# A change to a kernel

A Trainium2 kernel in raw Bass. Each change is traced through the code before it is run; then its result is given, and at the end why.

## The inputs

From the reference program:

~~~python
kernel_name = 'mk_flamingo_gated_d1_seqx_r4_073d47'
~~~

The reference program's inputs, by name, type and shape:

~~~text
x: float32 [32, 128, 256]
ctx_1024: float32 [32, 128, 256]
g_xattn: float32 [1]
g_ffn: float32 [1]
L0_xattn_igate_w: float32 [8, 768]
L0_xattn_igate_b: float32 [8]
L0_xattn_fgate_w: float32 [8, 768]
L0_xattn_fgate_b: float32 [8]
L0_xattn_ln_scale: float32 [256]
L0_ffn_wg: float32 [256, 8]
L0_ffn_w1: float32 [8, 256, 1024]
L0_ffn_b1: float32 [8, 1024]
L0_ffn_w2: float32 [8, 1024, 256]
L0_ffn_b2: float32 [8, 256]
~~~

## The kernel

This version passes the check below. Parts that the changes do not touch are left out, as marked.

~~~python
from contextlib import ExitStack
import concourse.bass as bass
from concourse import mybir
F32 = mybir.dt.float32
F32R = mybir.dt.float32r
BF16 = mybir.dt.bfloat16
I32 = mybir.dt.int32
U32 = mybir.dt.uint32
ALU = mybir.AluOpType
ACT = mybir.ActivationFunctionType
AX_X = mybir.AxisListType.X
P = 128
LN_EPS = 1e-5
NORM_EPS = 1e-6
# ... lines 15 to 17 left out
def flamingo_block(nc, x, ctx_in, g_xattn, g_ffn, igate_w, igate_b, fgate_w, fgate_b, ln_scale,
                   wg, w1, b1, w2, b2, out):
    B, S, D = x.shape
    HEADS = igate_w.shape[0]
    DH = D // HEADS
    DC = D // P
    E, _, HID = w1.shape
    HC = HID // P
    TOP = 2
    N = B * S
    CAP = -(-TOP * N // E)
    assert out.shape[0] == N + CAP
    assert S == P and HEADS * DH == D and CAP % P == 0 and B % 16 == 0
    GB = 4
    GROUPS = B // GB
    GW = GB * S
# ... lines 34 to 37 left out
    VW = DH + 1
    VWIN = 3 * VW
    LPAD = 96
    SLOT_TILES = CAP // P
    W = E * SLOT_TILES
# ... lines 43 to 49 left out
    xn_dram = nc.dram_tensor("xn_scratch", [N, D + E], F32, kind="Internal").ap()
    x_rows = x.rearrange("b s d -> (b s) d")
    ctx_rows = ctx_in.rearrange("b s d -> (b s) d")
    with ExitStack() as keep:
        def sb(name, shape, dt=F32, stack=keep):
            return stack.enter_context(nc.sbuf_tensor(name, shape, dt))
        def sem(name):
            return keep.enter_context(nc.semaphore(name))
        ident = sb("ident", [P, P])
# ... lines 59 to 62 left out
        w_raw2 = sb("w_raw2", [P, HC, D])
        b1_rows = sb("b1_rows", [E * HC, P])
        b1_cols = sb("b1_cols", [P, E * HC])
        b2_all = sb("b2_all", [P, E, D])
        gx = sb("gx", [P, 2])
        tanh_g = sb("tanh_g", [P, 2])
        logits = sb("logits", [P, B, E])
# ... lines 70 to 82 left out
        qT = sb("qT", [P, DC, N], stack=att)
        kT = sb("kT", [P, DC, N], stack=att)
        cell = ExitStack()
        q_rows = sb("q_rows", [P, 2, GB, D], stack=cell)
# ... lines 87 to 90 left out
        gate_rows = sb("gate_rows", [2 * HEADS, 3 * D], stack=cell)
# ... lines 92 to 96 left out
        PW = PAIR_TILES * S
        ig_p = sb("ig_p", [P, PAIR_TILES, S], stack=cell)
        fg_p = sb("fg_p", [P, PAIR_TILES, S], stack=cell)
# ... lines 100 to 110 left out
        parts = sb("parts", [P, 2, PARTS, PW], BF16, stack=cell)
        ones_row = sb("ones_row", [P, S], stack=cell)
        zero_row = sb("zero_row", [P, S], stack=cell)
        nmT = sb("nmT", [P, B * HEADS], stack=cell)
        mask_bf = sb("mask_bf", [P, 4, S], BF16, stack=cell)
# ... lines 116 to 122 stand in the diff
        den = sb("den", [P, 2, HEADS], stack=cell)
        den2 = sb("den2", [P, 2, HEADS], stack=cell)
        rden = sb("rden", [P, 2, HEADS], stack=cell)
        hn = sb("hn", [P, 2, HEADS, DH], stack=cell)
        h_st = sb("h_st", [P, 2, 6], stack=cell)
# ... lines 128 to 130 left out
        h_sc = sb("h_sc", [P, 2, D], stack=cell)
        ls = sb("ls", [P, D], stack=cell)
        ls_t = sb("ls_t", [P, D], stack=cell)
# ... lines 134 to 138 left out
        xnT = sb("xnT", [P, DC, S], stack=cell)
        wg_sb = sb("wg_sb", [P, DC, E], stack=cell)
        wg_pad = sb("wg_pad", [P, DC, LPAD // E, E], stack=cell)
        gates_only = ExitStack()
        x_in = sb("x_in", [P, 2, GB, D], stack=gates_only)
        c_in = sb("c_in", [P, 2, GB, D], stack=gates_only)
        gates_only.close()
        x_c = sb("x_c", [P, 4, D], stack=cell)
        c_c = sb("c_c", [P, 4, D], stack=cell)
        x1 = sb("x1", [P, 4, D], stack=cell)
        xn = sb("xn", [P, 4, D], stack=cell)
# ... lines 150 to 173 left out
        before = rt("before", [P, TOP, E, B])
        after = rt("after", [P, E, B])
# ... lines 176 to 209 left out
        ps = keep.enter_context(nc.psum_tensor("ps", [P, 8, 512], F32))
# ... lines 211 to 230 left out
        gate_done = sem("gate_done")
# ... lines 232 to 239 left out
        const_v = sem("const_v")
        pe_ld = [sem("pe_ld0"), sem("pe_ld1")]
# ... lines 242 to 246 left out
        exp_done = sem("exp_done")
        cT_done = sem("cT_done")
        h_ps = sem("h_ps")
        p1_seq = sem("p1_seq")
# ... lines 251 to 262 left out
        xnT_done = sem("xnT_done")
        lg_ps = sem("lg_ps")
        lg_done = sem("lg_done")
        x1_st = [sem("x1_st0"), sem("x1_st1")]
        xn_st = [sem("xn_st0"), sem("xn_st1")]
        dump_st = sem("dump_st")
# ... lines 269 to 301 left out
        y_ps = sem("y_ps")
        yb_done = sem("yb_done")
        yw_done = sem("yw_done")
        six_done = sem("six_done")
        y_st = sem("y_st")
        MISC = 6
# ... lines 308 to 314 stand in the diff
        def last_use(m):
            return 3 if m >= 3 else m + HC - max(n for n in range(HC) if n % 3 == m)
        def live(step, n):
            return not isinstance(step, int) or 0 <= step < n
        block = keep.enter_context(nc.Block())
        @block.sync
        def _(sp):
            def load_group(g, k):
                if not isinstance(g, int) or g >= 2:
                    sp.wait_ge(kT_ps, 2 * (g - 1))
                    sp.sem_inc(waited, 1)
                sp.dma_start(c_in[:, k], ctx_rows[bass.ds(g * GW, GW)].rearrange("(b p) d -> p b d", p=P)).then_inc(c_ld[k], 16)
# ... lines 327 to 329 left out
                sp.dma_start(x_in[:, k], x_rows[bass.ds(g * GW, GW)].rearrange("(b p) d -> p b d", p=P)).then_inc(x_ld[k], 16)
# ... lines 331 to 337 left out
            sp.dma_start(ls[:], ln_scale.rearrange("(a d) -> a d", a=1).broadcast_to([P, D])).then_inc(misc_ld, 16)
            sp.dma_start(gx[:, 0:1], g_xattn.rearrange("(a d) -> a d", a=1).broadcast_to([P, 1])).then_inc(misc_ld, 16)
            sp.dma_start(gx[:, 1:2], g_ffn.rearrange("(a d) -> a d", a=1).broadcast_to([P, 1])).then_inc(misc_ld, 16)
            sp.dma_start(wg_sb[:], wg.rearrange("(c p) e -> p c e", p=P)).then_inc(misc_ld, 16)
            load_group(2, 0)
            load_group(3, 1)
            for g in range(4, GROUPS):
                load_group(g, g % 2)
# ... lines 346 to 352 stand in the diff
                    sp.wait_ge(gate_st[k], 16 * (t + 1) * GROUPS // (2 * PAIR_TILES))
                sp.dma_start(fg_p[:, t], pairs[t * BT:(t + 1) * BT, HEADS:2 * HEADS]).then_inc(pair_ld[t], 16)
                sp.dma_start(ig_p[:, t], pairs[t * BT:(t + 1) * BT, 0:HEADS]).then_inc(pair_ld[t], 16)
            def store_parts(t):
                ts = slice(t * S, (t + 1) * S)
                sp.wait_ge(sc_v[t], A_SPLIT)
                sp.dma_start(a_dram[t * BT:(t + 1) * BT].rearrange("b h j s -> (b h) j s"), parts[:, 0, :, ts]).then_inc(part_st[t], 16)
                sp.wait_ge(sc_v[t], M_SPLIT)
                sp.dma_start(m_dram[:, t * BT:(t + 1) * BT].rearrange("j b h s -> (b h) j s"), parts[:, 1, :, ts]).then_inc(part_st[t], 16)
            def load_qk(i, r):
                pair, t = 2 * i + r, r % 2
                if later(pair, 2):
# ... lines 365 to 373 stand in the diff
                sp.dma_start(z_lhs[PARTS:PARTS + KA, slots],
                             a_dram[bass.ds(2 * pair, 2)].rearrange("b h j s -> (h j) b s")).then_inc(pe_ld[t], 16)
                sp.dma_start(z_rhs[0:PARTS, slots],
                             m_dram[:, bass.ds(2 * pair, 2)].rearrange("j b h s -> j b (h s)")).then_inc(pe_ld[t], 16)
            def pair_rows(rows, pair):
                return rows[bass.ds(2 * pair * S, 2 * S)].rearrange("(b p) d -> p b d", p=P)
            def load_c(i, r):
                pair, t = 2 * i + r, r % 2
                if later(pair, 2):
                    sp.wait_ge(v_ready, 2 * pair - 2)
                sp.dma_start(c_c[:, 2 * t:2 * t + 2], pair_rows(ctx_rows, pair)).then_inc(cc_ld[t], 16)
            def load_x(i, r):
                pair, t = 2 * i + r, r % 2
                if later(pair, 2):
                    sp.wait_ge(x1_done, 2 * pair - 2)
                sp.dma_start(x_c[:, 2 * t:2 * t + 2], pair_rows(x_rows, pair)).then_inc(xc_ld[t], 16)
            def store_rows(i, r):
# ... lines 391 to 394 left out
                sp.dma_start(pair_rows(xn_dram, pair)[:, :, 0:D], xn[:, 2 * t:2 * t + 2]).then_inc(xn_st[t], 16)
            load_gates(0)
            sp.wait_ge(dump_st, 16)
# ... lines 398 to 403 left out
            sp.wait_ge(q_done, GB * GROUPS)
            sp.wait_ge(kT_ps, DC * GROUPS)
# ... lines 406 to 411 left out
            sp.wait_ge(qT_done, GROUPS)
            sp.wait_ge(kT_done, DC * GROUPS)
# ... lines 414 to 419 left out
            sp.dma_start(b2_all[:], b2.rearrange("(a e) d -> a e d", a=1).broadcast_to([P, E, D])).then_inc(w_ld, 16)
# ... lines 421 to 432 left out
            sp.dma_start(xn_dram[:, D:D + E].rearrange("(b p) e -> p b e", p=P), gw_all[:]).then_inc(gw_st, 16)
            with sp.Fori(1, E) as e:
# ... lines 435 to 437 left out
                sp.dma_start(w_raw1[:], w1[bass.ds(e, 1)].rearrange("e (c p) h -> p (e c) h", p=P)).then_inc(w_ld, 16)
                sp.wait_ge(w2h_done, e)
                sp.wait_ge(w2l_done, e)
                sp.dma_start(w_raw2[:], w2[bass.ds(e, 1)].rearrange("e (k p) d -> p (e k) d", p=P)).then_inc(w_ld, 16)
            sp.wait_ge(y_st, 16 * E * SLOT_TILES)
        @block.gpsimd
        def _(pool):
            nc.gpsimd.memset(ident[:], 0.0).then_inc(rt_c, 1)
# ... lines 446 to 450 left out
            def group_rstd(g, k):
# ... lines 452 to 457 left out
                nc.gpsimd.tensor_scalar(g_var[:], g_mv[:, k, :, 1], LN_EPS, None, ALU.add).then_inc(rstd_seq, 1)
# ... lines 459 to 466 left out
            nc.gpsimd.tensor_copy(ident_bf[:], ident[:]).then_inc(const_ready, 1)
# ... lines 468 to 471 left out
            nc.gpsimd.affine_select(out=mask_bf[:], in_=mask_bf[:], compare_op=ALU.is_ge, fill=MASKED, base=0,
                                    pattern=[[0, 4], [1, S]], channel_multiplier=-1).then_inc(const_ready, 1)
            nc.gpsimd.memset(z_lhs[0:PARTS], 1.0).then_inc(const_ready, 1)
            for g in range(2, 4):
                group_rstd(g, g % 2)
                for j in range(PARTS):
                    if (j < 2) == (g == 2):
                        pool.wait_ge(rt_c, 5 + j)
                        nc.gpsimd.affine_select(out=z_rhs[:, 0].rearrange("p (h s) -> p h s", h=HEADS),
                                                in_=z_rhs[:, 0].rearrange("p (h s) -> p h s", h=HEADS),
                                                compare_op=ALU.not_equal, fill=1.0, base=-(PARTS + j),
                                                pattern=[[-PARTS, HEADS], [0, S]], channel_multiplier=1).then_inc(rt_c, 1)
# ... lines 484 to 490 left out
            for e in range(E):
                nc.gpsimd.memset(rank[:, :, e:e + 1], float(E - e)).then_inc(rt_p, 1)
# ... lines 493 to 510 left out
            def row_rstd(i, r):
# ... lines 512 to 518 left out
                nc.gpsimd.tensor_scalar(x_var[:], x_mv[:, k, 1:2], LN_EPS, None, ALU.add).then_inc(x_pool, 1)
# ... lines 520 to 523 left out
                nc.gpsimd.tensor_scalar(x_bias[:, k], x_mv[:, k, 0:1], x_rstd[:, k], -1.0, ALU.mult, ALU.mult).then_inc(x_rs, 1)
# ... lines 525 to 536 left out
            pool.wait_ge(lg_done, B)
# ... lines 538 to 540 left out
            nc.gpsimd.tensor_copy(iota_rep[:], iota_bf[:].unsqueeze(1).broadcast_to([P, QK, P])).then_inc(rep_done, 1)
            for q in range(4):
                if q == 2:
                    pool.wait_ge(gw_v, 7)
                    nc.gpsimd.tensor_tensor(gval[:], probs[:], grec[:].unsqueeze(1).broadcast_to([P, TOP, B]), ALU.mult).then_inc(gw_p, 1)
                    pool.wait_ge(gw_p, 1)
                    nc.gpsimd.tensor_scalar(gw_t[:], gval[:], tanh_g[:, 1:2], None, ALU.mult).then_inc(gw_p, 1)
                    pool.wait_ge(gw_p, 2)
                    nc.gpsimd.tensor_tensor(gw_e[:].rearrange("p k b e -> p (k b) e"), chosen[:].rearrange("p k b e -> p (k b) e"),
                                            gw_t[:].rearrange("p k b -> p (k b)").unsqueeze(2).broadcast_to([P, KT, E]),
                                            ALU.mult).then_inc(gw_p, 1)
                    pool.wait_ge(gw_p, 3)
                    nc.gpsimd.tensor_tensor(gw_all[:], gw_e[:, 0], gw_e[:, 1], ALU.add).then_inc(gw_p, 1)
                pool.wait_ge(hot_v, q + 1)
                ks = slice(q * QK, (q + 1) * QK)
                nc.gpsimd.tensor_tensor(colval[:, ks, 0], colhot[:, ks], tile1[:, ks].unsqueeze(2).broadcast_to([P, QK, W]),
                                        ALU.mult).then_inc(cv_id, 1)
# ... lines 558 to 561 left out
            pool.wait_ge(dump_st, 16)
            def gather(u, k):
# ... lines 564 to 568 left out
                nc.gpsimd.tensor_copy(g_ix[:, k], gather_idx[:, bass.ds(u * UT, UT)]).then_inc(ix_done, 1)
                pool.wait_ge(ix_done, u + 1)
                pool.sem_inc(waited, 1)
                for j in range(UT):
                    nc.gpsimd.indirect_dma_start(xg[:, k, j], None, xn_dram,
                                                 bass.IndirectOffsetOnAxis(ap=g_ix[:, k, j:j + 1], axis=0)).then_inc(xg_ld[k], 16)
            def scatter(u, k):
# ... lines 576 to 578 left out
                nc.gpsimd.tensor_copy(s_ix[:, k], scatter_idx[:, bass.ds(u * UT, UT)]).then_inc(six_done, 1)
                pool.wait_ge(six_done, u + 1)
                for j in range(UT):
                    pool.wait_ge(yw_done, UT * u + j + 1)
                    pool.sem_inc(waited, 1)
                    nc.gpsimd.indirect_dma_start(out, bass.IndirectOffsetOnAxis(ap=s_ix[:, k, j:j + 1], axis=0),
                                                 y_w[:, k, j], None, compute_op=ALU.add).then_inc(y_st, 16)
# ... lines 586 to 599 left out
        def _(act):
            def copy_kT(g):
                for c in range(DC):
                    act.wait_ge(kT_ps, DC * g + c + 1)
                    nc.scalar.copy(kT[:, c, bass.ds(g * GW, GW)], ps[:, c, :]).then_inc(kT_done, 1)
            def copy_gates(g, k):
# ... lines 606 to 608 left out
                nc.scalar.activation(gates_sb[:, k], ps[0:2 * HEADS, 4, :], ACT.Identity, bias=gate_b[:, 0:1]).then_inc(gate_done, 1)
                act.wait_ge(gate_done, g + 1)
                act.dma_start(gates_dram[:, bass.ds(g * GW, GW)], gates_sb[:, k]).then_inc(gate_st[k], 16)
            def softplus(t):
                ts = slice(t * S, (t + 1) * S)
                act.wait_ge(sc_v[t], 1)
                nc.scalar.activation(fe[:, ts], fa[:, ts], ACT.Exp).then_inc(sc_a[t], 1)
                act.wait_ge(sc_a[t], 1)
                nc.scalar.activation(fl[:, ts], fe[:, ts], ACT.Ln, bias=1.0).then_inc(sc_a[t], 1)
            def exp_max(t):
                ts = slice(t * S, (t + 1) * S)
                act.wait_ge(sc_v[t], 7)
                nc.scalar.activation(nm[:, ts], msum[:, ts], ACT.Exp, scale=-1.0).then_inc(sc_a[t], 1)
            for g in range(GROUPS):
                copy_kT(g)
                if g == 0:
                    act.wait_ge(wT_done, 1)
                    nc.scalar.copy(gate_wT[:], ps[:, 5, 0:3 * DC * 2 * HEADS].rearrange("p (c g) -> p c g", g=2 * HEADS)).then_inc(wT_copied, 1)
                    nc.scalar.copy(b1_cols[:], ps[:, 6, 0:E * HC]).then_inc(wT_copied, 1)
                    act.wait_ge(misc_ld, 16 * MISC)
                    nc.scalar.activation(tanh_g[:], gx[:], ACT.Tanh).then_inc(tg_done, 1)
                if g == GROUPS - 1:
# ... lines 631 to 633 left out
                if g == 4:
                    act.wait_ge(rt_c, 8)
                    for k in range(1, 4):
                        nc.scalar.copy(z_rhs[:, k], z_rhs[:, 0]).then_inc(const_ready, 1)
            copy_gates(GROUPS - 2, 0)
            exp_max(0)
            copy_gates(GROUPS - 1, 1)
            def decays(i, r):
                b, k = 4 * i + r, r % 2
                if later(b, 2):
                    act.wait_ge(cT_done, b - 1)
                act.wait_ge(z_ps, b + 1)
                nc.scalar.activation(decay[:, k], ps[:, 0:2, :].rearrange("p a b -> p (a b)"), ACT.Exp).then_inc(exp_done, 1)
            def values(i, r):
                b, k = 4 * i + r, r % 2
                if later(b, 2):
                    act.wait_ge(h_ps, b - 1)
                act.wait_ge(cc_ld[r // 2 % 2], 16 * (i + r // 4) + 16)
                nc.scalar.copy(v_ext[:, k, 0:HEADS * VW].rearrange("p (h e) -> p h e", e=VW)[:, :, 0:DH],
                                      c_c[:, r % 4].rearrange("p (h e) -> p h e", e=DH)).then_inc(v_ready, 1)
            def norm_rows(i, r):
                b, k, t = 4 * i + r, r % 2, r % 4
                if later(b, 4):
                    act.wait_ge(xnT_ps, b - 3)
                    act.wait_ge(xn_st[t // 2], 16 * (i + r // 4))
                act.wait_ge(x_rs, b + 1)
                nc.scalar.activation(xn[:, t], x1[:, t], ACT.Identity, bias=x_bias[:, k, 0:1],
                                     scale=x_rstd[:, k, 0:1]).then_inc(xn_done, 1)
            def copy_xnT(i, r):
                b = 4 * i + r
                if later(b, 1):
                    act.wait_ge(lg_ps, b)
                act.wait_ge(xnT_ps, b + 1)
                nc.scalar.copy(xnT[:], ps[:, 6, 0:DC * S].rearrange("p (c s) -> p c s", s=S)).then_inc(xnT_done, 1)
            def copy_logits(i, r):
                b = 4 * i + r
                act.wait_ge(lg_ps, b + 1)
                nc.scalar.copy(logits[:, bass.ds(b, 1)].rearrange("p a e -> p (a e)"), ps[:, 7, 0:E]).then_inc(lg_done, 1)
            def act_step(i, r):
                for stage, lag in ((copy_xnT, 5), (decays, 0), (copy_logits, 5), (norm_rows, 4), (values, 0)):
                    if live(4 * i + r - lag, B):
                        stage(i, r - lag)
            for r in range(8):
                act_step(0, r)
                if r == 2:
                    softplus(1)
# ... lines 680 to 687 left out
            nc.scalar.activation(rexp[:], rz[:], ACT.Exp).then_inc(rt_a, 1)
            for q in range(4):
                ks = slice(q * QK, (q + 1) * QK)
                act.wait_ge(pos_v[q // 2], 5 + q // 2)
                nc.scalar.copy(row_rep[:, q], row_i[:, ks].unsqueeze(2).broadcast_to([P, QK, P])).then_inc(row_done, 1)
                act.wait_ge(hot_v, q + 1)
                nc.scalar.mul(colval[:, ks, 1], colhot[:, ks], part_f[:, 0:1]).then_inc(cv_w, 1)
            def split_w(i, r):
                e, k = 2 * i + r // 2, r // 2 % 2
                act.wait_ge(w_ld, 32 * e + 48)
                if later(e, 2):
                    act.wait_ge(g1_ps, 2 * HC * (e - 1))
                nc.scalar.copy(w1h[:, k], w_raw1[:]).then_inc(w1h_done, 1)
                if later(e, 2):
                    act.wait_ge(y_ps, 2 * 2 * (e - 1))
                nc.scalar.copy(w2h[:, k], w_raw2[:]).then_inc(w2h_done, 1)
            def keep_weights(i, r):
                u, k = 4 * i + r, r % 2
                act.wait_ge(xg_ld[k], 16 * UT * (2 * i + r // 2 + 1))
                if later(u, 4):
                    act.wait_ge(yw_done, UT * (u - 3))
                nc.scalar.copy(w_u[:, r % 4].unsqueeze(2), xg[:, k, :, bass.ds(D + 2 * i + r // 2, 1)]).then_inc(wu_done, 1)
            def round_x(i, r):
                u, k = 4 * i + r, r % 2
                for c in range(DC):
                    act.wait_ge(xT_ps, DC * u + c + 1)
                    if later(u, 2):
                        act.wait_ge(g1_ps, HC * (u - 1))
                    nc.scalar.copy(xh[:, k, c], ps[:, c, :]).then_inc(xh_done, 1)
            def gelu(i, r):
                u = 4 * i + r
                for m in range(HC):
                    act.wait_ge(g1_ps, HC * u + m + 1)
                    if later(u, 1) or m >= 3:
                        act.wait_ge(hl_done, HC * u + m + 1 - last_use(m))
                    act.sem_inc(waited, 1)
                    nc.scalar.activation(hf[:, m % 3], ps[:, 2 + m % 3, :], ACT.Gelu,
                                         bias=b1_cols[:, bass.ds(HC * (2 * i + r // 2) + m, 1)]).then_inc(gelu_done, 1)
            def weigh_y(i, r):
                u, k = 4 * i + r, r % 2
                for j in range(UT):
                    if j % 2 == 0:
                        act.wait_ge(yb_done, 2 * u + j // 2 + 1)
                    if later(u, 2):
                        act.wait_ge(y_st, 16 * UT * (u - 1))
                    nc.scalar.mul(y_w[:, k, j], y_b[:, k, j], w_u[:, r % 4, j:j + 1]).then_inc(yw_done, 1)
            def act_unit(i, r):
                for stage, lag in ((gelu, 1), (keep_weights, 0), (round_x, 0), (split_w, 0), (weigh_y, 2)):
                    if live(4 * i + r - lag, UNITS) and (stage is not split_w or later(4 * i + r, 1) and r % 2 == 0):
# ... lines 737 to 749 left out
        def _(pe):
            def keep_clock(n, bank=7):
                for _ in range(n):
                    nc.tensor.matmul(ps[:, bank, 0:P], ident[:], ident[:], start=True, stop=True)
            pe.wait_ge(const_ready, 1)
            keep_clock(6)
            def turn_ctx(g, k):
                pe.wait_ge(c_ld[k], 16 * ((g - k) // 2) + 16 if isinstance(g, int) else 8 * (g - k) + 16)
                for c in range(DC):
                    if not isinstance(g, int) or g >= 1:
                        pe.wait_ge(kT_done, DC * (g - 1) + c + 1)
                    for b in range(GB):
                        last = nc.tensor.transpose(ps[:, c, b * S:(b + 1) * S], c_in[:, k, b, c * P:(c + 1) * P], ident[:])
                    last.then_inc(kT_ps, 1)
            def turn_q(g, k):
# ... lines 765 to 767 left out
                for c in range(DC):
                    for b in range(GB):
                        last = nc.tensor.transpose(ps[:, 2 + c, b * S:(b + 1) * S], q_rows[:, k, b, c * P:(c + 1) * P], ident[:])
                last.then_inc(qT_ps, 1)
            def gates(g):
                pe.wait_ge(qT_done, g + 1)
                pe.wait_ge(kT_done, DC * (g + 1))
                if not isinstance(g, int) or g >= 1:
                    pe.wait_ge(gate_done, g)
                for c in range(DC):
                    nc.tensor.matmul(ps[0:2 * HEADS, 4, :], gate_wT[:, c], qT[:, c, bass.ds(g * GW, GW)], start=(c == 0), stop=False)
                for c in range(DC):
                    last = nc.tensor.matmul(ps[0:2 * HEADS, 4, :], gate_wk[:, c], kT[:, c, bass.ds(g * GW, GW)], start=False, stop=(c == DC - 1))
                last.then_inc(gate_ps, 1)
            for g in range(GROUPS):
# ... lines 783 to 787 left out
                if g == 0:
                    pe.wait_ge(gw_ld, 16 * 3)
                    for c in range(3 * DC):
                        nc.tensor.transpose(ps[:, 5, c * 2 * HEADS:(c + 1) * 2 * HEADS], gate_rows[:, c * P:(c + 1) * P],
                                            ident[0:2 * HEADS, 0:2 * HEADS])
                    nc.tensor.transpose(ps[:, 6, 0:E * HC], b1_rows[:], ident[0:E * HC, 0:E * HC]).then_inc(wT_done, 1)
# ... lines 794 to 800 left out
            gates(GROUPS - 2)
            turn_q(GROUPS - 1, (GROUPS - 1) % 2)
            gates(GROUPS - 1)
            def turn_max(t):
                pe.wait_ge(sc_a[t], 3)
                nc.tensor.transpose(ps[:, 7, t * P:(t + 1) * P], nm[:, t * S:(t + 1) * S], ident[:]).then_inc(nmT_ps, 1)
            def exponents(i, r):
                b, t = 4 * i + r, r % 4
                pe.wait_ge(pe_ld[t // 2], LOADS * (i + r // 4) + LOADS)
                if later(b, 1):
                    pe.wait_ge(exp_done, b)
                for n in range(2):
                    nc.tensor.matmul(ps[:, n, :], z_lhs[:, t], z_rhs[:, t, n * 512:(n + 1) * 512], start=True, stop=False)
                    last = nc.tensor.matmul(ps[:, n, :], ident_bf[:], mask_bf[:].rearrange("p j s -> p (j s)"), start=False, stop=True)
                last.then_inc(z_ps, 1)
            def scores(i, r):
                b, t = 4 * i + r, r % 4
# ... lines 818 to 825 stand in the diff
                pe.wait_ge(cT_done, b + 1)
                pe.wait_ge(v_ready, b + 1)
# ... lines 828 to 834 stand in the diff
                b = 4 * i + r
                if later(b, 1):
                    pe.wait_ge(xnT_done, b)
                pe.wait_ge(xn_done, b + 1)
                for c in range(DC):
                    last = nc.tensor.transpose(ps[:, 6, c * S:(c + 1) * S], xn[:, r % 4, c * P:(c + 1) * P], ident[:])
                last.then_inc(xnT_ps, 1)
            def router(i, r):
                b = 4 * i + r
                if later(b, 1):
                    pe.wait_ge(lg_done, b)
                pe.wait_ge(xnT_done, b + 1)
                for c in range(DC):
                    last = nc.tensor.matmul(ps[:, 7, 0:LPAD], xnT[:, c], wg_pad[:, c].rearrange("p r e -> p (r e)"),
                                            start=(c == 0), stop=(c == DC - 1))
                last.then_inc(lg_ps, 1)
            def pe_step(i, r):
                for stage, lag in ((turn_xn, 5), (exponents, 0), (scores, 0), (router, 5), (head_sums, 1)):
                    if live(4 * i + r - lag, B):
                        stage(i, r - lag)
            pe.wait_ge(const_ready, CONSTS)
            pe.wait_ge(const_v, 4)
            for r in range(8):
                if r == 1:
                    turn_max(0)
                if r == 5:
                    turn_max(1)
                    pe.wait_ge(nmT_done, 2)
                pe_step(0, r)
# ... lines 864 to 873 left out
            pe.wait_ge(lg_done, B)
            for q in range(4):
# ... lines 876 to 880 left out
                for kt in range(q * QK, (q + 1) * QK):
                    last = nc.tensor.matmul(ps[:, 4, 0:2 * W], rowhot[:, kt], colval[:, kt].rearrange("p a w -> p (a w)"),
                                            start=(kt == 0), stop=(kt == KT - 1))
            last.then_inc(slot_ps, 1)
            def turn_x(i, r):
                u, k = 4 * i + r, r % 2
                pe.wait_ge(xg_ld[k], 16 * UT * (2 * i + r // 2 + 1))
                for c in range(DC):
                    if later(u, 1):
                        pe.wait_ge(xl_done, DC * (u - 1) + c + 1)
                    for j in range(UT):
                        last = nc.tensor.transpose(ps[:, c, j * P:(j + 1) * P], xg[:, k, j, c * P:(c + 1) * P], ident[:])
                    last.then_inc(xT_ps, 1)
            def hidden(i, r):
# ... lines 895 to 897 left out
                for m in range(HC):
                    bank = 2 + m % 3
                    if later(u, 1) or m >= 3:
                        pe.wait_ge(gelu_done, HC * u + m + 1 - last_use(m))
                    ms = slice(m * P, (m + 1) * P)
                    for c in range(DC):
# ... lines 904 to 907 left out
                        last = nc.tensor.matmul(ps[:, bank, :], w1l[:, wk, c, ms], xh[:, k, c], start=False, stop=(c == DC - 1))
                    last.then_inc(g1_ps, 1)
            def outputs(i, r):
# ... lines 911 to 914 left out
                for j in range(UT):
                    if j % 2 == 0 and later(u, 1):
                        pe.wait_ge(yb_done, 2 * (u - 1) + j // 2 + 1)
                    js = slice(j * P, (j + 1) * P)
                    o = ps[:, 5 + j // 2, (j % 2) * D:(j % 2 + 1) * D]
                    for m in range(HC):
                        nc.tensor.matmul(o, hh[:, k, m, js], w2h[:, wk, m], start=(m == 0), stop=False)
                        nc.tensor.matmul(o, hh[:, k, m, js], w2l[:, wk, m], start=False, stop=False)
                        last = nc.tensor.matmul(o, hl[:, k, m, js], w2h[:, wk, m], start=False, stop=(m == HC - 1))
                    if j % 2 == 1:
                        last.then_inc(y_ps, 1)
# ... lines 926 to 932 left out
                pe_unit(0, r)
            with pe.Fori(1, UNITS // 4) as i:
                for r in range(4):
                    pe_unit(i, r)
            for r in range(UNITS, UNITS + 2):
# ... lines 938 to 944 stand in the diff
                    dve.wait_ge(stats_done, g)
                if not isinstance(g, int) or g >= 2:
                    dve.wait_ge(q_done, GB * (g - 1))
                    dve.wait_ge(rstd_done, g - 1)
                for b in range(GB):
                    last = nc.vector.bn_stats(g_stats[:, b], x_in[:, k, b])
                last.then_inc(g_seq, 1)
                dve.wait_ge(g_seq, g + 1)
                dve.sem_inc(waited, 1)
                for b in range(GB):
                    last = nc.vector.bn_aggr(g_mv[:, k, b], g_stats[:, b])
                last.then_inc(stats_done, 1)
            def normalise(g, k):
# ... lines 958 to 961 left out
                for b in range(GB):
                    nc.vector.tensor_scalar(q_rows[:, k, b], x_in[:, k, b], g_mv[:, k, b, 0:1], g_rstd[:, k, b:b + 1],
                                            ALU.subtract, ALU.mult).then_inc(q_done, 1)
            def copy_qT(g):
                dve.wait_ge(qT_ps, g + 1)
                nc.vector.tensor_copy(qT[:, :, bass.ds(g * GW, GW)], ps[:, 2:4, :]).then_inc(qT_done, 1)
            def fgate_abs(t):
                dve.wait_ge(pair_ld[t], 16 * 2)
                nc.vector.scalar_tensor_tensor(out=fa[:, t * S:(t + 1) * S], in0=fg_p[:, t], scalar=-1.0, in1=fg_p[:, t], op0=ALU.mult,
                                               op1=ALU.min).then_inc(sc_v[t], 1)
            def scans(t):
                ts = slice(t * S, (t + 1) * S)
# ... lines 974 to 977 left out
                nc.vector.tensor_tensor_scan(cs[:, ts], ones_row[:], logf[:, ts], 0.0, ALU.mult, ALU.add).then_inc(sc_v[t], 1)
# ... lines 979 to 981 left out
                nc.vector.tensor_tensor_scan(mv[:, ts], zero_row[:], av[:, ts], LOWEST, ALU.add, ALU.max).then_inc(sc_v[t], 1)
                dve.wait_ge(sc_v[t], 5)
                nc.vector.tensor_scalar(negm[:, ts], mv[:, ts], -1.0, None, ALU.mult).then_inc(sc_v[t], 1)
                nc.vector.tensor_tensor(msum[:, ts], cs[:, ts], mv[:, ts], ALU.add).then_inc(sc_v[t], 1)
            def split_scans(t):
                ts = slice(t * S, (t + 1) * S)
# ... lines 988 to 999 left out
            def keep_max(t):
                dve.wait_ge(nmT_ps, t + 1)
                nc.vector.tensor_scalar(nmT[:, t * P:(t + 1) * P], ps[:, 7, t * P:(t + 1) * P], NORM_EPS, None, ALU.add).then_inc(nmT_done, 1)
            stats(0, 0)
            dve.wait_ge(wT_copied, 1)
            nc.vector.tensor_tensor(gate_wk[:], gate_wT[:, DC:2 * DC], gate_wT[:, 2 * DC:3 * DC], ALU.add).then_inc(wk_ready, 1)
            for g in range(1, GROUPS):
                if g >= 2:
                    copy_qT(g - 2)
                normalise(g - 1, (g - 1) % 2)
                if g == GROUPS - 1:
# ... lines 1011 to 1017 stand in the diff
                    nc.vector.memset(zero_row[:], 0.0)
                    dve.wait_ge(misc_ld, 16 * MISC)
                    nc.vector.tensor_copy(wg_pad[:], wg_sb[:].unsqueeze(2).broadcast_to([P, DC, LPAD // E, E])).then_inc(const_v, 1)
                    dve.wait_ge(tg_done, 1)
                    nc.vector.tensor_scalar(ls_t[:], ls[:], tanh_g[:, 0:1], None, ALU.mult).then_inc(const_v, 1)
            copy_qT(GROUPS - 2)
            scans(0)
            normalise(GROUPS - 1, (GROUPS - 1) % 2)
            split_scans(0)
            copy_qT(GROUPS - 1)
            def weigh(i, r):
                b, k = 4 * i + r, r % 2
                if later(b, 2):
# ... lines 1031 to 1054 stand in the diff
                nc.vector.reciprocal(rden[:, k], den2[:, k]).then_inc(p1_seq, 1)
# ... lines 1056 to 1062 stand in the diff
                nc.vector.bn_stats(h_st[:, r % 2], hrow[:, r % 2]).then_inc(p1_seq, 1)
            def head_mean(i, r):
                b, k = 4 * i + r, r % 2
                if later(b, 2):
                    dve.wait_ge(h_rs, b - 1)
                dve.wait_ge(p1_seq, 4 * b + 4)
                dve.sem_inc(waited, 1)
                nc.vector.bn_aggr(h_mv[:, k], h_st[:, k]).then_inc(h_stat, 1)
            def head_center(i, r):
                b, k = 4 * i + r, r % 2
                if later(b, 2):
                    dve.wait_ge(x1_done, b - 1)
                dve.wait_ge(h_stat, b + 1)
                nc.vector.scalar_tensor_tensor(out=h_sc[:, k], in0=hrow[:, k], scalar=h_mv[:, k, 0:1], in1=ls_t[:],
                                               op0=ALU.subtract, op1=ALU.mult).then_inc(hsc_done, 1)
            def residual(i, r):
# ... lines 1079 to 1081 left out
                if later(b, 4):
# ... lines 1083 to 1085 left out
                nc.vector.scalar_tensor_tensor(out=x1[:, t], in0=h_sc[:, k], scalar=h_rstd[:, k], in1=x_c[:, t],
                                               op0=ALU.mult, op1=ALU.add).then_inc(x1_done, 1)
            def row_stats(i, r):
                b = 4 * i + r
                if later(b, 1):
# ... lines 1091 to 1093 left out
            def row_mean(i, r):
                b, k = 4 * i + r, r % 2
                if later(b, 2):
# ... lines 1097 to 1106 left out
            dve.wait_ge(const_v, 4)
# ... lines 1108 to 1124 left out
            def over(t, n=E):
                return t.unsqueeze(2).broadcast_to([P, B, n])
# ... lines 1127 to 1130 left out
            dve.wait_ge(lg_done, B)
            nc.vector.tensor_reduce(rmax[:], logits[:], AX_X, ALU.max).then_inc(top_v, 1)
            dve.wait_ge(top_v, 1)
            nc.vector.tensor_tensor(rz[:], logits[:], over(rmax[:]), ALU.subtract).then_inc(top_v, 1)
            def first_key():
                dve.wait_ge(top_v, 2)
                nc.vector.scalar_tensor_tensor(out=rkey[:, 0], in0=rz[:], scalar=0.0, in1=rank[:], op0=ALU.is_ge,
                                               op1=ALU.mult).then_inc(top_v, 1)
# ... lines 1139 to 1147 left out
            def drop_first():
                dve.wait_ge(rt_a, 1)
                nc.vector.scalar_tensor_tensor(out=score[:], in0=chosen[:, 0], scalar=-2.0, in1=rexp[:],
                                               op0=ALU.mult, op1=ALU.add).then_inc(top_v, 1)
# ... lines 1152 to 1157 left out
            def second_key():
                dve.wait_ge(top_v, 8)
                nc.vector.tensor_tensor(rkey[:, 1], req[:], rank[:], ALU.mult).then_inc(top_v, 1)
            def pos_before(k):
                dve.wait_ge(count_ps, k + 1)
                nc.vector.tensor_tensor_scan(before[:, k].rearrange("p e b -> p (e b)"), reset[:].rearrange("p e b -> p (e b)"),
                                             ps[:, 2 * k, 0:E * B], 0.0, ALU.mult, ALU.add).then_inc(pos_v[k], 1)
            def pos_after():
                dve.wait_ge(pos_v[1], 1)
                nc.vector.scalar_tensor_tensor(out=after[:], in0=before[:, 1], scalar=-1.0,
                                               in1=before[:, 0, :, B - 1:B].broadcast_to([P, E, B]),
                                               op0=ALU.add, op1=ALU.add).then_inc(pos_v[1], 1)
            def pos_first():
                dve.wait_ge(pos_v[0], 1)
                nc.vector.scalar_tensor_tensor(out=loc[:, 0], in0=before[:, 0], scalar=-1.0,
                                               in1=ps[:, 1, 0:E * B].rearrange("p (e b) -> p e b", b=B),
                                               op0=ALU.add, op1=ALU.add).then_inc(pos_v[0], 1)
            def pos_second():
                dve.wait_ge(pos_v[1], 2)
                nc.vector.tensor_tensor(loc[:, 1], after[:], ps[:, 3, 0:E * B].rearrange("p (e b) -> p e b", b=B),
                                        ALU.add).then_inc(pos_v[1], 1)
            def pos_own(k):
                dve.wait_ge(pos_v[k], 2 + k)
                nc.vector.tensor_tensor(locsel[:, k], loc[:, k], onehot[:, k], ALU.mult).then_inc(pos_v[k], 1)
# ... lines 1182 to 1340 left out
~~~

## The check

Each version is built for the chip and then run in the instruction-level simulator with its race detector on. The run must end, and the outputs must be finite and agree with the reference within bounds. A version can fail by a data race, a semaphore race, a deadlock, NaN or inf, wrong values, a read of memory that it has not written, or a refusal by the build. The simulator fills memory that was never written with NaN and refuses most reads of bytes that still belong to an earlier tile.

## Change 1, to the kernel above

~~~diff
--- before.py
+++ after.py
@@ -116,7 +116,8 @@
         z_lhs = sb("z_lhs", [P, 4, S], BF16, stack=cell)
         z_rhs = sb("z_rhs", [P, 4, HEADS * S], BF16, stack=cell)
         k_st = sb("k_st", [P, 2, DC, 2, S], stack=cell)
-        q_bd = sb("q_bd", [P, 2, DC, 4, 2, S], stack=cell)
+        q_st = sb("q_st", [P, 2, DC, 2, S], stack=cell)
+        zero_rows = sb("zero_rows", [P, CAP * D // P], stack=cell)
         v_ext = sb("v_ext", [P, 2, (HEADS + 2) * VW], stack=cell)
         decay = sb("decay", [P, 2, HEADS * S], stack=cell)
         cT = sb("cT", [P, 2, HEADS * S], stack=cell)
@@ -308,7 +309,7 @@
         A_SPLIT, M_SPLIT = 14, 15
         CONSTS = 10
         NJ = 4
-        LOADS = 16 * (NJ + 3)
+        LOADS = 16 * 4
         LAST_LAG = 5
         def later(step, n):
             return not isinstance(step, int) or step >= n
@@ -346,7 +347,7 @@
                 if g == 5:
                     sp.wait_ge(const_v, 2)
                     sp.dma_start(out[N:N + CAP].rearrange("(p j) d -> p (j d)", p=P),
-                                 q_bd[:, 1].rearrange("p c j b s -> p (c j b s)")).then_inc(dump_st, 16)
+                                 zero_rows[:]).then_inc(dump_st, 16)
             pairs = gates_dram.rearrange("h (b s) -> b h s", s=S)
             def load_gates(t):
                 for k in range(2):
@@ -365,9 +366,7 @@
                     sp.wait_ge(s_ps, 2 * pair - 2)
                 two = bass.ds(2 * pair * S, 2 * S)
                 sp.dma_start(k_st[:, t], kT[:, :, two].rearrange("p c (b s) -> p c b s", s=S)).then_inc(pe_ld[t], 16)
-                for j in range(NJ):
-                    sp.dma_start(q_bd[j * DH:(j + 1) * DH, t, :, j],
-                                 qT[j * DH:(j + 1) * DH, :, two].rearrange("p c (b s) -> p c b s", s=S)).then_inc(pe_ld[t], 16)
+                sp.dma_start(q_st[:, t], qT[:, :, two].rearrange("p c (b s) -> p c b s", s=S)).then_inc(pe_ld[t], 16)
             def load_z(i, r):
                 pair, t = 2 * i + r, r % 2
                 slots = slice(2 * t, 2 * t + 2)
@@ -818,8 +817,10 @@
                 if later(b, 1):
                     pe.wait_ge(cT_done, b)
                 for c in range(DC):
-                    last = nc.tensor.matmul(ps[:, 2 + c, :].rearrange("p (j s) -> p j s", s=S), k_st[:, t // 2, c, t % 2],
-                                            q_bd[:, t // 2, c, :, t % 2], start=True, stop=True)
+                    for j in range(NJ):
+                        js = slice(j * DH, (j + 1) * DH)
+                        last = nc.tensor.matmul(ps[:, 2 + j, c * S:(c + 1) * S], k_st[js, t // 2, c, t % 2],
+                                                q_st[js, t // 2, c, t % 2], start=True, stop=True)
                 last.then_inc(s_ps, 1)
             def head_sums(i, r):
                 b, k = 4 * i + r, r % 2
@@ -828,7 +829,7 @@
                 if later(b, 1):
                     pe.wait_ge(hn_done, b)
                 for h in range(HEADS):
-                    last = nc.tensor.matmul(ps[:, 4 + h // 4, (h % 4) * P:(h % 4) * P + VWIN], cT[:, k, h * S:(h + 1) * S],
+                    last = nc.tensor.matmul(ps[:, 2 + h // 2, (2 + h % 2) * P:(2 + h % 2) * P + VWIN], cT[:, k, h * S:(h + 1) * S],
                                             v_ext[:, k, h * VW:h * VW + VWIN], start=True, stop=True)
                 last.then_inc(h_ps, 1)
             def turn_xn(i, r):
@@ -938,7 +939,7 @@
                 pe_unit(0, r)
         @block.vector
         def _(dve):
-            nc.vector.memset(q_bd[:, 0], 0.0).then_inc(const_v, 1)
+            nc.vector.memset(zero_rows[:, 0:CAP * D // P // 2], 0.0).then_inc(const_v, 1)
             def stats(g, k):
                 dve.wait_ge(x_ld[k], 16 * ((g - k) // 2) + 16 if isinstance(g, int) else 8 * (g - k) + 16)
                 if not isinstance(g, int) or g >= 1:
@@ -1011,7 +1012,7 @@
                     fgate_abs(0)
                 stats(g, g % 2)
                 if g == 3:
-                    nc.vector.memset(q_bd[:, 1], 0.0).then_inc(const_v, 1)
+                    nc.vector.memset(zero_rows[:, CAP * D // P // 2:], 0.0).then_inc(const_v, 1)
                 if g == 4:
                     nc.vector.memset(ones_bf[:], 1.0)
                     nc.vector.memset(ones_row[:], 1.0)
@@ -1031,24 +1032,28 @@
                     dve.wait_ge(h_ps, b - 1)
                 dve.wait_ge(exp_done, b + 1)
                 dve.wait_ge(s_ps, b + 1)
-                nc.vector.scalar_tensor_tensor(out=cT[:, k], in0=ps[:, 2:4, :].rearrange("p a b -> p (a b)"),
-                                               scalar=float(DH) ** -0.5, in1=decay[:, k], op0=ALU.mult,
+                nc.vector.scalar_tensor_tensor(out=cT[:, k].rearrange("p (c j s) -> p c j s", j=NJ, s=S),
+                                               in0=ps[:, 2:6, 0:DC * S].rearrange("p j (c s) -> p c j s", s=S),
+                                               scalar=float(DH) ** -0.5,
+                                               in1=decay[:, k].rearrange("p (c j s) -> p c j s", j=NJ, s=S), op0=ALU.mult,
                                                op1=ALU.mult).then_inc(cT_done, 1)
-            hp = ps[:, 4:6, :].rearrange("p a (h w) -> p (a h) w", w=P)
+            hp = ps[:, 2:6, 2 * P:4 * P].rearrange("p a (h w) -> p a h w", w=P)
+            def pairs_of(t):
+                return t.rearrange("p (a h) -> p a h", h=2).unsqueeze(3)
             hrow = hn[:].rearrange("p k h e -> p k (h e)")
             def head_den(i, r):
                 b, k = 4 * i + r, r % 2
                 if later(b, 2):
                     dve.wait_ge(hsc_done, b - 1)
                 dve.wait_ge(h_ps, b + 1)
-                nc.vector.scalar_tensor_tensor(out=den[:, k].unsqueeze(2), in0=hp[:, :, DH:DH + 1], scalar=NORM_EPS,
-                                               in1=nmT[:, bass.ds(b * HEADS, HEADS)].unsqueeze(2),
+                nc.vector.scalar_tensor_tensor(out=pairs_of(den[:, k]), in0=hp[:, :, :, DH:DH + 1], scalar=NORM_EPS,
+                                               in1=pairs_of(nmT[:, bass.ds(b * HEADS, HEADS)]),
                                                op0=ALU.subtract, op1=ALU.max, reverse0=True).then_inc(p1_seq, 1)
             def head_den2(i, r):
                 k = r % 2
                 dve.wait_ge(p1_seq, 4 * (4 * i + r) + 1)
-                nc.vector.scalar_tensor_tensor(out=den2[:, k].unsqueeze(2), in0=hp[:, :, DH:DH + 1], scalar=NORM_EPS,
-                                               in1=den[:, k].unsqueeze(2), op0=ALU.add, op1=ALU.max).then_inc(p1_seq, 1)
+                nc.vector.scalar_tensor_tensor(out=pairs_of(den2[:, k]), in0=hp[:, :, :, DH:DH + 1], scalar=NORM_EPS,
+                                               in1=pairs_of(den[:, k]), op0=ALU.add, op1=ALU.max).then_inc(p1_seq, 1)
             def head_rden(i, r):
                 k = r % 2
                 dve.wait_ge(p1_seq, 4 * (4 * i + r) + 2)
@@ -1056,7 +1061,8 @@
             def head_scale(i, r):
                 k = r % 2
                 dve.wait_ge(p1_seq, 4 * (4 * i + r) + 3)
-                nc.vector.tensor_tensor(hn[:, k], hp[:, :, 0:DH], rden[:, k].unsqueeze(2).broadcast_to([P, HEADS, DH]),
+                nc.vector.tensor_tensor(hn[:, k].rearrange("p (a h) e -> p a h e", h=2), hp[:, :, :, 0:DH],
+                                        pairs_of(rden[:, k]).broadcast_to([P, HEADS // 2, 2, DH]),
                                         ALU.mult).then_inc(hn_done, 1)
             def head_stats(i, r):
                 dve.wait_ge(hn_done, 4 * i + r + 1)
~~~

### Trace

1. The diff, hunk by hunk.
- Allocation: `q_bd` goes; `q_st [P,2,DC,2,S]` and `zero_rows [P, CAP*D//P]` arrive, on stack `cell`.
- `LOADS` goes from 16*(NJ+3) to 16*4; it bounds `pe_ld[t]`.
- The dump DMA into `out[N:N+CAP]` reads `zero_rows`.
- `load_qk`: four DMAs per pair become one, on `pe_ld[t]`.
- `scores`: 8 matmuls with K=32, into banks 2+j, columns c*S.
- `head_sums`: output moves from banks 4,5 to banks 2+h//2, columns (2+h%2)*128 onwards.
- Two memsets now write halves of `zero_rows`, on `const_v`.
- `weigh` reads `ps[:, 2:6, 0:DC*S]`; `hp` becomes `ps[:, 2:6, 2*P:4*P]` with four dims; `head_den`, `head_den2` and `head_scale` follow.

2. Shapes. `o` in `outputs` holds two D-wide pieces in a 512-wide bank, and `bn_aggr` takes one 6-wide record per row; `exponents` writes HEADS*S as 2*512, so HEADS=8. In `load_qk` the removed code covers the partitions with NJ*DH = 4*32, giving DH=32, D=256, DC=2. VW=33, VWIN=99. The old dump source `q_bd[:, 1]` had 2*4*2*128 = 2048 floats per partition, which equals CAP*D/P, so CAP=1024.

3. Are the dump bytes written? The first memset writes columns 0:1024 and the `g == 3` memset 1024:2048. The DMA waits `sp.wait_ge(const_v, 2)`. The `const_v` increments are memset, memset, `wg_pad`, `ls_t`: total 4, as `dve.wait_ge(const_v, 4)` wants. All from the one DVE stream. Closed.

4. Load counts. Per pair slot: `k_st` 16, `q_st` 16, two `load_z` DMAs 32, total 64 = `LOADS`. At t=0, step 0 waits for 64, step r=4 waits for 128. No wait still counts seven. The four DMAs share a semaphore, but the wait asks for the full total of one pair. The next pair on that slot is issued after `s_ps` reaches 2*pair-2, which follows the previous consumer's wait. Closed.

5. Space: old 4096 floats; new 1024+2048 = 3072 floats, 4 KiB less per partition. Tiles after them shift down by 4 KiB. The overlays allocated after `cell` closes, and their guards, are left out, so nothing is concluded there.

6. Do the scores keep their values? Old: block-diagonal q zeroed every row except j's 32, so bank 2+c, block j held head 4c+j. New: `k_st[js]` and `q_st[js]` contract exactly those 32 rows, output at bank 2+j, column c*128. Both operands start at 0/32/64/96, which the Trainium skill's TensorE page allows as row tiles. `weigh` reads `p j (c s) -> p c j s` and writes `(c j s)`, i.e. head 4c+j at block 4c+j. Correct.

7. Row tiles. The Trainium skill's PSUM page makes two different row tiles of one tiling mode writing one bank and quadrant at once a collision. j=0..3 use banks 2..5, one each; c=1 returns to the same bank with the same row tile. Closed inside `scores`. Every matmul is `start=True, stop=True`, so a cleared written bit changes no accumulation: neighbouring columns keep data.

8. Head sums. h=0 goes to bank 2, columns 256:355; h=1 to 384:483; h=7 to bank 5, 384:483. Scores use 0:256. Bytes are disjoint. `hp[p, a, h]` is head 2a+h; `pairs_of` splits 8 as (4,2). `head_scale` output `(a h) e` matches. `v_ext` read ends at 7*33+99 = 330 = 10*33, inside. Values agree.

9. Operand forms. `weigh`'s in0 has three free strides (c 128, j 512, s 1), in a `scalar_tensor_tensor`. The Trainium skill gives the two-tensor layout as three 3-D patterns; it does not say how many this instruction takes. That remains an open build risk. `hp[:, :, :, DH:DH+1]` has only two non-unit dims. Only one tensor of each instruction is in PSUM: `decay`, `nmT`, `den` and `rden` are SBUF.

10. Banks. Before, `weigh` read banks 2,3 while `head_sums` wrote 4,5. Now both touch banks 2..5 over all partitions. Is a head-sum write ordered against a score read? PE order in `pe_step`: `scores` lag 0, `router` lag 5, `head_sums` lag 1. Trip r=1: `scores(1)` waits `cT_done >= 1`, writes, increments `s_ps` to 2. No router is live. `head_sums(0)` waits `cT_done >= 1` and `v_ready >= 1`; `later(0,1)` is false. The cT wait is already met, so its writes to banks 2..5 follow once `v_ready >= 1` is met.
DVE: `weigh(1)` waits `exp_done >= 2` and `s_ps >= 2`, then reads banks 2..5. `later(1,2)` is false, so no `h_ps` wait. Nothing makes PE wait for `cT_done >= 2` before `head_sums(0)`, and nothing makes `weigh(1)` wait for `h_ps >= 1`. The two are unordered.

11. Middle trip b=10: `scores(10)` waits `cT_done >= 10`; `head_sums(9)` waits `cT_done >= 10`, `v_ready >= 10`, `hn_done >= 9`. `weigh(10)` waits `h_ps >= 9`, i.e. `head_sums(8)`, plus `s_ps >= 11`. Again `head_sums(9)` and `weigh(10)` have no edge. At the last b, `head_sums(B-2)` and `weigh(B-1)` stand the same way. Could DVE program order supply an edge through the head chain of 9? Its `head_den(9)` waits `h_ps >= 10`; if placed before `weigh(10)` it would order them. That step table is left out. `weigh`'s `h_ps` wait of b-1 would then be redundant, which suggests the other order, but does not prove it.

12. Test both orders.
- `weigh(b)` before the head chain of b-1: step 10's pair stays unordered.
- Head chain of b-1 before `weigh(b)`: the collision with `weigh(b)` closes, and `scores(b+1)`, which waits `cT_done >= b+1`, would follow the head reads as well.
- With `weigh` first, `scores(b+1)` also becomes free after `cT_done = b+1` while `head_den(b-1)` to `head_scale(b-1)` still read banks 2..5: a second conflict.
The old separate banks and the `h_ps, b - 1` guard fit the first order, where `weigh` leads.

13. Would disjoint columns excuse it? The PSUM page says that two engines on one bank and quadrant at once raise the collision error even for disjoint columns, and asks for semaphores per bank. So byte separation is no defence.

14. Weighing: values, counts, dump bytes and row tiles hold. The strongest fault is PE `head_sums(b-1)` against DVE `weigh(b)` in banks 2..5, first at b=1, with `scores(b+1)` against the head reads behind it. The deciding DVE order is unseen but likely. A refusal over the three-stride operand in `weigh` is second. The forecast is a PSUM bank conflict reported as a data race.

Verdict before the run: it fails with a data race (chance of passing: 17 in 100).

### Result

The version was refused by the build.

~~~text
AssertionError: scalar_tensor_tensor: in0 lowers to [[4096, 128], [128, 2], [512, 4], [1, 128]], which has 3 free dimensions of more than one element; the compiler back end takes at most two besides the partition dimension (contiguous dimensions merge: slice or rearrange the operand so that they do, or issue one scalar_tensor_tensor per outer index) (the compiler back end: "ScalarTensorTensor instruction requires 2D or 3D inputs")
  line 940, in flamingo_block: @block.vector
  line 1115, in _: dve_step(0, r)
  line 1112, in dve_step: stage(i, r - lag)
  line 1035, in weigh: nc.vector.scalar_tensor_tensor(out=cT[:, k].rearrange("p (c j s) -> p c j s", j=NJ, s=S),
~~~

## Trying a fix

Step 9 left this open: in `weigh`, `in0` keeps [128, 2], [512, 4] and [1, 128], for c, j and s, which cannot merge; `scalar_tensor_tensor` takes two. One instruction per c cures it. `head_scale`, a `tensor_tensor`, reads `hp` through three such dimensions too; as a precaution it is split likewise.

~~~diff
--- before.py
+++ after.py
@@ -1033,9 +1033,12 @@
                 dve.wait_ge(exp_done, b + 1)
                 dve.wait_ge(s_ps, b + 1)
-                nc.vector.scalar_tensor_tensor(out=cT[:, k].rearrange("p (c j s) -> p c j s", j=NJ, s=S),
-                                               in0=ps[:, 2:6, 0:DC * S].rearrange("p j (c s) -> p c j s", s=S),
-                                               scalar=float(DH) ** -0.5,
-                                               in1=decay[:, k].rearrange("p (c j s) -> p c j s", j=NJ, s=S), op0=ALU.mult,
-                                               op1=ALU.mult).then_inc(cT_done, 1)
+                for c in range(DC):
+                    cs_c = slice(c * NJ * S, (c + 1) * NJ * S)
+                    last = nc.vector.scalar_tensor_tensor(out=cT[:, k, cs_c].rearrange("p (j s) -> p j s", s=S),
+                                                          in0=ps[:, 2:6, c * S:(c + 1) * S],
+                                                          scalar=float(DH) ** -0.5,
+                                                          in1=decay[:, k, cs_c].rearrange("p (j s) -> p j s", s=S),
+                                                          op0=ALU.mult, op1=ALU.mult)
+                last.then_inc(cT_done, 1)
             hp = ps[:, 2:6, 2 * P:4 * P].rearrange("p a (h w) -> p a h w", w=P)
             def pairs_of(t):
@@ -1062,7 +1065,9 @@
                 k = r % 2
                 dve.wait_ge(p1_seq, 4 * (4 * i + r) + 3)
-                nc.vector.tensor_tensor(hn[:, k].rearrange("p (a h) e -> p a h e", h=2), hp[:, :, :, 0:DH],
-                                        pairs_of(rden[:, k]).broadcast_to([P, HEADS // 2, 2, DH]),
-                                        ALU.mult).then_inc(hn_done, 1)
+                for h in range(2):
+                    last = nc.vector.tensor_tensor(hn[:, k].rearrange("p (a h) e -> p a h e", h=2)[:, :, h], hp[:, :, h, 0:DH],
+                                                   pairs_of(rden[:, k])[:, :, h].broadcast_to([P, HEADS // 2, DH]),
+                                                   ALU.mult)
+                last.then_inc(hn_done, 1)
             def head_stats(i, r):
                 dve.wait_ge(hn_done, 4 * i + r + 1)
~~~

Each `weigh` piece reads four runs of 128, and each `head_scale` piece four runs of 32, so two free dimensions remain. Values stay equal, and one increment on the last piece keeps `cT_done` and `hn_done` unchanged, as `stats` does. The refusal hid steps 10 to 13: head sums and score reads now share banks 2 to 5 without an edge. That conflict is the main risk, and left-out overlays add a smaller one. Chance of passing: 50 in 100.

The patched version failed with a data race.

~~~text
PsumBankConflict: PSUM bank conflict (core 0): Activation READ(ps) and the earlier PE WRITE(ps) both use PSUM bank 4, partitions 0-31, and nothing orders them: the earlier instruction is PE instruction #189 and engine Activation is only synchronized with PE instructions through #178. Two engines may not access one 2048-byte PSUM bank within the same 32-partition quadrant at the same time, reads included and whether or not their bytes overlap (here partitions 0-127 on PE and 0-15 on Activation): the bank is one single-ported RAM per partition and the hardware does not arbitrate. On trn2 the NEFF runs to completion and NRT reports TRAINIUM_NC_ERROR_TYPE_PSUM_COLLISION (NRT_EXEC_COMPLETED_WITH_ERR, code 1004), a colliding read can return corrupted data and a colliding Activation or DVE write is mostly dropped; measured for every pairing of a PE write, an Activation read or write and a DVE read or write in one block, clean across quadrants and across banks. Order the two with a semaphore wait, or put them on different banks. (neuron-cc's scheduler fences such pairs, in a pass concourse d
~~~

### A second try, on top of the first

The first try cured the refusal; a bank conflict that it hid now shows. The Activation read of bank 4, partitions 0-15, is `copy_gates`, with 16 rows. PE #189, on partitions 0-127, is likely in `scores(0)`, whose j=2 now goes to bank 4 instead of bank 2 or 3; Activation is synchronized only through #178. PE never waits for the last `gate_done`. Previously `head_sums(0)` was first there, behind `v_ready`, which follows those copies. The message is cut after "concourse d". Moving to banks 2 to 5 set off steps 10 to 12 too. A repair needs `gate_done` at GROUPS before the first scores, `h_ps` at b before `weigh(b)`, and `hn_done` at b - 1 before `scores(b)`. Separate banks are unavailable: all eight are taken.

~~~diff
--- before.py
+++ after.py
@@ -817,4 +817,6 @@
                 if later(b, 1):
                     pe.wait_ge(cT_done, b)
+                if later(b, 2):
+                    pe.wait_ge(hn_done, b - 1)
                 for c in range(DC):
                     for j in range(NJ):
@@ -856,4 +858,5 @@
             pe.wait_ge(const_ready, CONSTS)
             pe.wait_ge(const_v, 4)
+            pe.wait_ge(gate_done, GROUPS)
             for r in range(8):
                 if r == 1:
@@ -1029,6 +1032,6 @@
             def weigh(i, r):
                 b, k = 4 * i + r, r % 2
-                if later(b, 2):
-                    dve.wait_ge(h_ps, b - 1)
+                if later(b, 1):
+                    dve.wait_ge(h_ps, b)
                 dve.wait_ge(exp_done, b + 1)
                 dve.wait_ge(s_ps, b + 1)
~~~

The gate wait needs only copies whose matmuls PE has already issued. `weigh(b)` then follows `head_sums(b - 1)`, and `scores(b)` follows the head reads of b - 2, so banks 2 to 5 pass between the engines in order. The `hn_done` count is the one `head_sums(b - 1)` already awaits, only earlier. If the unseen step table puts `head_scale(b - 2)` after `weigh(b)`, this deadlocks; a lag of one is likelier. Left-out uses of the banks remain a risk. Chance of passing: 66 in 100.

The patched version passed the check.

The check's pass confirms the patched version builds and its bank accesses are ordered; it was not run on a chip. The `gate_done` wait orders the reported pair; the other two order the pairs of steps 10 to 12. No run tested them or the `head_scale` split alone, and the `h_ps` and `hn_done` waits rest on the unseen step table. "Separate banks are unavailable" holds only for the layout as written: `turn_xn`'s 256 columns and `router`'s 96 could share bank 7, given further waits, but that frees one bank, and the eight head sums would have to be packed closer than 128 columns apart to fit in it.

## Why change 1 failed

The rule comes from the message: `scalar_tensor_tensor` takes at most two free dimensions of more than one element. Before the change the whole operand was a merged "p (a b)" view, which stayed inside the rule.

The second rule is the bank's: two engines may not use one bank and quadrant unordered, even on disjoint bytes. An output moved to a bank must therefore be ordered against every other engine's reads and writes of that bank in the quadrants it touches.

On a chip. The build refuses this version, so no program exists and nothing reaches a chip.

The trace in hindsight. Step 9 found the place and the three strides, then left it as "an open build risk": it did not set them against a limit. Step 14 put a refusal second to a race that steps 11 and 12 called dependent on the DVE order, although a refusal comes before any simulation.

Step 13 was right that disjoint columns are no defence: the message of the first try's bank conflict says "whether or not their bytes overlap". That conflict was another one, however, between `copy_gates` and PE in bank 4. Step 7 looked only inside `scores`, and step 10 compared only PE with DVE, so neither asked who had used banks 4 and 5 last before the loop. Step 10's flat "The two are unordered", and the first try's "without an edge", went too far: as step 11 says, `head_den(b-1)` placed before `weigh(b)` would order them, and that order is not printed. The pair of steps 10 to 12, `head_sums(b-1)` against `weigh(b)`, was never reported by a run; the patched version orders it. That it did not deadlock shows that `head_scale(b - 2)` does not stand behind `weigh(b)`, but not that the two added waits were needed.

To carry over. When a change gives any operand of a `scalar_tensor_tensor` a permuted view, write out each operand's [step, count] list, merge contiguous neighbours, and count the free dimensions longer than one: more than two is refused at build, before any race can show. When it also moves outputs to other banks, list every other engine's use of those banks, the phase before the loop included, and find the wait that orders each against the new use.
